# Modulated projection, top-2 routing and capacity-limited expert feed-forward with residual

A Trainium2 kernel in raw Bass, and a series of changes to it. Each change is traced through the code, then its result is given.

The kernel modulates 16 groups of 512 tokens on TensorE, turns the results back into rows with router logits, and on VectorE picks two experts per token and a slot for each choice. GpSimd scatters the rows into `slot_rows`, where every expert owns a region of `ROWS_E` = 3072 rows. SP fills the unused slots of each expert with rows from `empty_sb`, then loads blocks of 384 rows into `xg`. TensorE, ScalarE and VectorE run each block through two split-precision products with a gelu between them, and GpSimd adds the gated result into `out`, which already holds a copy of `x`. `plan` gives SP, TensorE, ScalarE and VectorE the same block range per expert and GpSimd the total, `holes` gives SP the fill counts, and semaphores such as `plan_step`, `holes_ready` and `block_loaded` order the work.

## The inputs

The reference program's inputs, by name, type and shape:

~~~text
x: float32 [128, 64, 256]
cond_1024: float32 [128, 256]
L0_cond_weight: float32 [256, 256]
L0_ffn_wr: float32 [8, 256]
L0_ffn_w1: float32 [8, 256, 1024]
L0_ffn_b1: float32 [8, 1024]
L0_ffn_w2: float32 [8, 1024, 256]
L0_ffn_b2: float32 [8, 256]
~~~

## The kernel

This version passes the check below.

~~~python
from contextlib import ExitStack
import numpy as np
import concourse.bass as bass
from concourse import mybir
F32 = mybir.dt.float32
F32R = mybir.dt.float32r
BF16 = mybir.dt.bfloat16
I32 = mybir.dt.int32
ALU = mybir.AluOpType
ACT = mybir.ActivationFunctionType
AX_X = mybir.AxisListType.X
P = 128
B, S, D = 128, 64, 256
E, F, TOP_K = 8, 1024, 2
T = B * S
CAP = max(8, int(max(1, T * TOP_K // E) * 1.25))
KC = D // P
FC = F // P
EPS = 1e-8
TILES = 4
ROWS = TILES * P
GROUPS = T // ROWS
GB = ROWS // S
PAIR = 2
SETS = GROUPS // PAIR
TS = PAIR * TILES
X_RING = 4
ROW_RING = 5
SET_ROWS = 16 * TOP_K * TS
GATE_AT = P
UPPER_AT = P + E
ID_AT = 2 * P + E
ROW = 272
SUBS = 3
SLOTS = SUBS * P
BLOCKS = -(-CAP // SLOTS)
EARLY = 4
LEAST = 5
ROWS_E = (BLOCKS + 1) * SLOTS
SLOT_ROWS = (E + 2) * ROWS_E
RING = 4
H_BANKS = 3
OPEN = 2
assert ROWS == 512 and T % (4 * ROWS) == 0 and BLOCKS < 16 and LEAST * SLOTS <= CAP
WCOLS = KC * F
PIECE = 512
PIECES = 2 * WCOLS // PIECE
PAD = SUBS * P
NO_SLOT = float(1 << 16)
BIG = 3.0e38
assert SLOT_ROWS < NO_SLOT
def build(nc, x, x_t, cond_t, w, wr_t, w1, b1_t, w2, b2, ident, tri, expert_low, slot_base, token_ids,
          block_consts, spare_ids, plan_consts, out):
    slot_rows = nc.dram_tensor("slot_rows", [SLOT_ROWS, ROW], F32, kind="Internal").ap()
    x_cols = x_t.rearrange("(k p) (g n) -> g p k n", p=P, n=ROWS)
    x_copy = x.rearrange("b s d -> (b s d)").rearrange("(g q r) -> g q r", g=GROUPS, q=16)
    out_copy = out[0:T, :].rearrange("t d -> (t d)").rearrange("(g q r) -> g q r", g=GROUPS, q=16)
    w1_rows = w1.rearrange("e (k p) f -> e p k f", p=P)
    w2_rows = w2.rearrange("e (c p) d -> e p c d", p=P)
    with ExitStack() as ctx:
        def sb(name, shape, dt=F32):
            return ctx.enter_context(nc.sbuf_tensor("sb_" + name, shape, dt))
        def sem(name):
            return ctx.enter_context(nc.semaphore(name))
        bank = [ctx.enter_context(nc.psum_tensor(f"bank{i}", [P, 512], F32)) for i in range(8)]
        back_sb = sb("back", [P, 2 * (P + E)])
        ident_sb = back_sb[:, 0:P]
        tri_f = sb("tri_f", [P, P])
        tri_sb = sb("tri", [P, P], BF16)
        ones_sb = sb("ones", [P, P], BF16)
        low_sb = sb("expert_low", [P, E])
        base_sb = sb("slot_base", [P, E])
        ids_sb = sb("ids", [P, T // P], I32)
        w_sb = sb("w", [P, KC, D])
        wsq_sb = sb("wsq", [P, KC, D])
        b1_sb = sb("b1", [P, E * FC])
        b2_sb = sb("b2", [P, E * D])
        warm_sb = sb("warm", [P, 1])
        b1_now = [sb(f"b1_now{u}", [P, FC]) for u in range(2)]
        empty_sb = sb("empty", [P, SUBS, ROW])
        plan_sb = sb("plan_consts", [P, BLOCKS + (E + 1) * E])
        block_sb = sb("block_consts", [P, EARLY])
        spare_sb = sb("spare_ids", [P, SUBS], I32)
        steps_e = sb("steps_e", [P, E, BLOCKS])
        count_e = sb("count_e", [P, E + 1])
        sums_e = sb("sums_e", [P, E + 1, E])
        before_e = sb("before_e", [P, E + 1])
        plan = sb("plan", [P, E + 1], I32)
        late_sb = sb("late", [P, EARLY, SETS - 1])
        need_f = sb("need_f", [P, EARLY])
        need = sb("need", [P, EARLY], I32)
        filled_e = sb("filled_e", [P, E])
        full_e = sb("full_e", [P, E])
        part_e = sb("part_e", [P, E + 1])
        holes = sb("holes", [P, E + 1], I32)
        ys_t = sb("ys_t", [P, KC, B])
        ysq_t = sb("ysq_t", [P, KC, B])
        var_t = sb("var_t", [P, KC * B])
        root_t = sb("root_t", [P, KC * B])
        tmp_t = sb("tmp_t", [P, KC * B])
        d_t = sb("d_t", [P, KC, B])
        x_in = [sb(f"x{i}", [P, KC, ROWS]) for i in range(X_RING)]
        hid_t = [sb(f"hid_t{i}", [P, KC, ROWS]) for i in range(2)]
        rows = [sb(f"rows{i}", [P, TS, ROW]) for i in range(ROW_RING)]
        RE = [P, TS, E]
        rest = sb("rest", RE)
        hit = sb("hit", RE)
        first = sb("first", RE)
        second = sb("second", RE)
        mask = sb("mask", RE, BF16)
        of_set = sb("of_set", [P, E], BF16)
        before = sb("before", [P, E], BF16)
        slot_e = sb("slot_e", RE)
        over = sb("over", RE)
        top = sb("top", [P, 2, TS])
        low = sb("low", [P, 2, TS])
        gap = sb("gap", [P, TS])
        ratio = sb("ratio", [P, TS])
        gate = sb("gate", [P, 2, TS])
        picked = sb("picked", [P, 2, TS, E])
        weighed = sb("weighed", [P, 2, TS, E])
        slots = [sb(f"slots{i}", [P, 2, TS], I32) for i in range(ROW_RING)]
        w_raw = sb("w_raw", [P, 2 * WCOLS])
        w_hi = [sb(f"w_hi{u}", [P, 2 * WCOLS], F32R) for u in range(2)]
        w_lo = [sb(f"w_lo{u}", [P, 2 * WCOLS], F32R) for u in range(2)]
        xg = sb("xg", [P, SUBS, ROW])
        gates = sb("gates", [P, SUBS, E])
        ids_now = sb("ids_now", [P, SUBS], I32)
        XT = KC * SLOTS
        xt_hi = sb("xt_hi", [P, XT], F32R)
        xt_lo = sb("xt_lo", [P, XT], F32R)
        h_raw = [sb(f"h_raw{i}", [P, SLOTS]) for i in range(RING)]
        h_hi = [sb(f"h_hi{i}", [P, SLOTS], F32R) for i in range(RING)]
        h_lo = [sb(f"h_lo{i}", [P, SLOTS], F32R) for i in range(RING)]
        x_flat = [x_in[j][:, :, :].rearrange("p k n -> p (k n)") for j in range(EARLY)]
        y_early = [[x_flat[j][:, s * D:(s + 1) * D] for s in range(SUBS)] for j in range(EARLY)]
        y_later = [sb(f"y{s}", [P, D])[:, :] for s in range(SUBS)]
        add_early = [sb(f"add_early{j}", [P, SUBS], I32) for j in range(EARLY)]
        add_later = sb("add_later", [P, SUBS], I32)
        cond_in = sem("cond_in")
        w_in = sem("w_in")
        const_in = sem("const_in")
        late_in = sem("late_in")
        set_dve = sem("set_dve")
        empty_ready = sem("empty_ready")
        slots_zero = sem("slots_zero")
        holes_ready = sem("holes_ready")
        filled = sem("filled")
        set_pe = sem("set_pe")
        set_act = sem("set_act")
        w_loaded = sem("w_loaded")
        x_loaded = [sem(f"x_loaded{i}") for i in range(X_RING)]
        xs_ready = sem("xs_ready")
        m_done = sem("m_done")
        hid_ready = sem("hid_ready")
        back_done = sem("back_done")
        row_copied = sem("row_copied")
        step = sem("step")
        gap_ready = sem("gap_ready")
        ratio_ready = sem("ratio_ready")
        mask_ready = sem("mask_ready")
        counted = sem("counted")
        pos_done = sem("pos_done")
        list_ready = sem("list_ready")
        placed = [sem(f"placed{u}") for u in range(2)]
        need_ready = sem("need_ready")
        totals_read = sem("totals_read")
        plan_step = sem("plan_step")
        plan_ready = sem("plan_ready")
        out_written = sem("out_written")
        pool_paced = sem("pool_paced")
        sp_paced = sem("sp_paced")
        bias_now = sem("bias_now")
        block_loaded = sem("block_loaded")
        t_done = sem("t_done")
        meta_done = sem("meta_done")
        w_hi_done = sem("w_hi_done")
        w_lo_done = sem("w_lo_done")
        xt_hi_done = sem("xt_hi_done")
        xt_ready = sem("xt_ready")
        h_open = sem("h_open")
        gelu_done = sem("gelu_done")
        h_ready = sem("h_ready")
        y_done = sem("y_done")
        y_read = sem("y_read")
        y_ready = sem("y_ready")
        added = sem("added")
        y_free = sem("y_free")
        CONSTS = 9
        LATE = 3
        SPLIT_AT = (2, 3, 4, 5)
        assert PIECES == 2 * len(SPLIT_AT)
        m_bank = [[bank[0], bank[1]], [bank[2], bank[3]]]
        back_bank = [bank[4], bank[5], bank[6]]
        pos_bank = bank[7]
        COUNT_AT = TS * E
        EARLY_AT = COUNT_AT + E
        x_bank = [bank[0], bank[1]]
        y_bank = [bank[2], bank[3], bank[7]]
        h_bank = [bank[4], bank[5], bank[6]]
        out_filled = 16 * (SUBS + GROUPS)
        def sets_placed(s):
            return SET_ROWS * (s // 2 + 1)
        def plan_of(eng, e):
            both = eng.value_load(plan[0:1, bass.ds(e, 1)], min_val=0)
            before = both // 16
            return before, before + both % 16 + LEAST
        def all_blocks(eng):
            return eng.value_load(plan[0:1, E:E + 1], min_val=16 * E * LEAST) // 16
        block = ctx.enter_context(nc.Block())
        @block.sync
        def _(sp):
            def load_x(g):
                sp.dma_start(x_in[g % X_RING][:, :, :], x_cols[g, :, :, :]).then_inc(x_loaded[g % X_RING], 16)
            def copy_x(g):
                sp.dma_start(out_copy[g, :, :], x_copy[g, :, :]).then_inc(out_written, 16)
            def load_weights(e):
                sp.dma_start(w_raw[:, 0:WCOLS].rearrange("p (k f) -> p k f", k=KC),
                             w1_rows[e, :, :, :]).then_inc(w_loaded, 16)
                sp.dma_start(w_raw[:, WCOLS:2 * WCOLS].rearrange("p (c d) -> p c d", c=FC),
                             w2_rows[e, :, :, :]).then_inc(w_loaded, 16)
            def rows_at(first):
                return slot_rows[bass.ds(first, SLOTS), :].rearrange("(s p) c -> p s c", p=P)
            def block_rows(e, j):
                return rows_at(e * ROWS_E + j * SLOTS)
            load_x(0)
            sp.dma_start(w_sb[:, :, :], w.rearrange("(k p) o -> p k o", p=P)).then_inc(w_in, 16)
            for g in range(1, X_RING):
                load_x(g)
            sp.wait_ge(set_dve, 1)
            for s in range(SUBS):
                sp.dma_start(out[T + s * P:T + (s + 1) * P, :], empty_sb[:, s, 0:D]).then_inc(out_written, 16)
            load_weights(0)
            for g in range(X_RING, GROUPS):
                sp.wait_ge(m_done, KC * (g - X_RING + 1))
                load_x(g)
                if g == X_RING + 2:
                    for tile, src in ((plan_sb, plan_consts), (b1_sb, b1_t),
                                      (b2_sb, b2.rearrange("e d -> (e d)").partition_broadcast(P))):
                        sp.dma_start(tile[:, :], src).then_inc(late_in, 16)
                if g == X_RING:
                    sp.wait_ge(empty_ready, 1)
                    sp.dma_start(block_rows(0, 0), empty_sb[:, :, :]).then_inc(slots_zero, 16)
                if g >= GROUPS // 2:
                    copy_x(g - GROUPS // 2)
            sp.wait_ge(w_lo_done, PIECES)
            load_weights(1)
            def load_block(e, j, b):
                sp.wait_ge(t_done, b)
                sp.sem_inc(sp_paced)
                sp.wait_ge(meta_done, b)
                sp.sem_inc(sp_paced)
                sp.dma_start(xg[:, :, :], block_rows(e, j)).then_inc(block_loaded, 16)
            def fill_holes(e):
                both = sp.value_load(holes[0:1, e:e + 1], min_val=1, max_val=CAP * 8 + LEAST)
                with sp.Fori(0, both % 8) as i:
                    sp.dma_start(rows_at(e * ROWS_E + both // 8 + i * SLOTS), empty_sb[:, :, :]).then_inc(filled, 16)
                return both % 8
            sp.wait_ge(need_ready, 1)
            for j in range(EARLY):
                sets = sp.value_load(need[0:1, j:j + 1], min_val=2, max_val=SETS)
                sp.wait_ge(placed[0], (sets + 1) // 2 * SET_ROWS)
                sp.sem_inc(sp_paced)
                sp.wait_ge(placed[1], sets // 2 * SET_ROWS)
                sp.sem_inc(sp_paced)
                if j > 0:
                    sp.wait_ge(t_done, j)
                    sp.wait_ge(meta_done, j)
                sp.dma_start(xg[:, :, :], block_rows(0, j)).then_inc(block_loaded, 16)
                if j == 0:
                    sp.sem_inc(filled, 16)
                    sp.wait_ge(holes_ready, 1)
                    n_holes = fill_holes(0)
                    sp.wait_ge(filled, n_holes * 16 + 16)
                    sp.sem_inc(sp_paced)
                else:
                    for e in range(3 * j - 2, min(3 * j + 1, E)):
                        fill_holes(e)
                for g in range(GROUPS // 2 + 2 * j, GROUPS // 2 + 2 * j + 2):
                    copy_x(g)
            n_holes = sp.value_load(holes[0:1, E:E + 1], min_val=E, max_val=E * LEAST)
            sp.wait_ge(filled, n_holes * 16 + 16)
            sp.sem_inc(sp_paced)
            for s in range(SETS - 2, SETS):
                sp.wait_ge(placed[s % 2], sets_placed(s))
            sp.wait_ge(plan_ready, 1)
            _, end = plan_of(sp, 0)
            with sp.Fori(EARLY, end) as b:
                load_block(0, b, b)
            sp.wait_ge(w_lo_done, PIECES * 2)
            load_weights(2)
            with sp.Fori(1, E - 2) as e:
                start, end = plan_of(sp, e)
                with sp.Fori(start, end) as b:
                    load_block(e, b - start, b)
                sp.wait_ge(w_lo_done, PIECES * (e + 2))
                load_weights(e + 2)
            with sp.Fori(E - 2, E) as e:
                start, end = plan_of(sp, e)
                with sp.Fori(start, end) as b:
                    load_block(e, b - start, b)
            n_all = all_blocks(sp)
            sp.wait_ge(added, n_all * (16 * SUBS))
            sp.sem_inc(sp_paced)
        @block.gpsimd
        def _(pool):
            for s in range(SETS):
                if s >= 2:
                    pool.wait_ge(placed[s % 2], sets_placed(s - 2))
                else:
                    pool.wait_ge(slots_zero, 16)
                pool.wait_ge(list_ready, s + 1)
                for j in range(TS):
                    for c in range(TOP_K):
                        pool.indirect_dma_start(
                            slot_rows, bass.IndirectOffsetOnAxis(slots[s % ROW_RING][:, c, j:j + 1], axis=0),
                            rows[s % ROW_RING][:, j, :], None, bounds_check=SLOT_ROWS - 1, oob_is_err=False,
                        ).then_inc(placed[s % 2], 16)
            pool.sem_inc(y_free, EARLY * SUBS + 1)
            pool.wait_ge(out_written, out_filled)
            def add_block(y, ids, b):
                for s in range(SUBS):
                    pool.wait_ge(y_ready, b * SUBS + (s + 1))
                    pool.sem_inc(pool_paced)
                    pool.indirect_dma_start(
                        out, bass.IndirectOffsetOnAxis(ids[:, s:s + 1], axis=0),
                        y[s], None, compute_op=ALU.add,
                    ).then_inc(added, 16)
                pool.wait_ge(added, b * (16 * SUBS) + 16 * SUBS)
            for j in range(EARLY):
                add_block(y_early[j], add_early[j], j)
            pool.wait_ge(plan_ready, 1)
            n_all = all_blocks(pool)
            with pool.Fori(EARLY, n_all) as b:
                add_block(y_later, add_later, b)
                pool.sem_inc(y_free, SUBS)
        @block.tensor
        def _(pe):
            pe.wait_ge(set_dve, 4)
            for o in range(KC):
                for k in range(KC):
                    last = pe.matmul(bank[7][:, o * B:(o + 1) * B], wsq_sb[:, k, o * P:(o + 1) * P],
                                     ysq_t[:, k, :], start=(k == 0), stop=(k == KC - 1))
            last.then_inc(set_pe, 1)
            def modulate(g):
                pe.wait_ge(xs_ready, KC * (g + 1))
                for o in range(KC):
                    if g >= 2:
                        pe.wait_ge(hid_ready, KC * (g - 2) + o + 1)
                    for k in range(KC):
                        mm = pe.matmul(m_bank[g % 2][o][:, :], w_sb[:, k, o * P:(o + 1) * P],
                                       x_in[g % X_RING][:, k, :], start=(k == 0), stop=(k == KC - 1))
                    mm.then_inc(m_done, 1)
            def turn_back(g):
                pe.wait_ge(hid_ready, KC * (g + 1))
                for j in range(TILES):
                    t = g * TILES + j
                    tile = back_bank[t % 3]
                    if t >= 3:
                        pe.wait_ge(row_copied, t - 2)
                    pe.matmul(tile[:, 0:P + E], hid_t[g % 2][:, 0, j * P:(j + 1) * P], back_sb[:, 0:P + E],
                              start=True, stop=True)
                    pe.matmul(tile[:, P:2 * P + E], hid_t[g % 2][:, 1, j * P:(j + 1) * P],
                              back_sb[:, P + E:2 * (P + E)], start=False, stop=True,
                              skip_group_check=True).then_inc(back_done, 1)
            def positions(s):
                pe.wait_ge(mask_ready, s + 1)
                if s > 0:
                    pe.wait_ge(counted, s)
                if s == SETS - 1:
                    for j in range(TS):
                        pe.matmul(pos_bank[:, COUNT_AT:COUNT_AT + E], ones_sb[:, :], mask[:, j, :],
                                  start=(j == 0), stop=False)
                    pe.matmul(pos_bank[:, COUNT_AT:COUNT_AT + E], ones_sb[:, :], before[:, :], start=False, stop=True)
                elif s > 0:
                    col = pos_bank[:, EARLY_AT + s - 1:EARLY_AT + s]
                    pe.matmul(col, ones_sb[:, :], before[:, 0:1], start=True, stop=True)
                if s == SETS - 2:
                    col = pos_bank[:, EARLY_AT + s:EARLY_AT + s + 1]
                    for j in range(TS):
                        pe.matmul(col, ones_sb[:, :], mask[:, j, 0:1], start=(j == 0), stop=False)
                    pe.matmul(col, ones_sb[:, :], before[:, 0:1], start=False, stop=True)
                pe.matmul(pos_bank[:, 0:TS * E], tri_sb[:, :], mask[:, :, :].rearrange("p j e -> p (j e)"),
                          start=True, stop=False)
                for j in range(1, TS):
                    pe.matmul(pos_bank[:, j * E:TS * E], ones_sb[:, :],
                              mask[:, 0:TS - j, :].rearrange("p j e -> p (j e)"), start=False, stop=False)
                pe.matmul(pos_bank[:, 0:TS * E].rearrange("p (j e) -> p j e", e=E), ones_sb[:, :],
                          before[:, :].unsqueeze(1).to_broadcast(RE), start=False, stop=True).then_inc(pos_done, 1)
            pe.wait_ge(w_in, 16)
            pe.wait_ge(const_in, 16 * CONSTS)
            modulate(0)
            for g in range(1, GROUPS):
                modulate(g)
                if g >= 3 and g % 2 == 1:
                    positions((g - 3) // 2)
                turn_back(g - 1)
            turn_back(GROUPS - 1)
            def transpose_block():
                for k in range(KC):
                    for s in range(SUBS):
                        mm = pe.transpose(x_bank[k][:, s * P:(s + 1) * P],
                                          xg[:, s, k * UPPER_AT:k * UPPER_AT + P], ident_sb)
                mm.then_inc(t_done, 1)
            def first_product(u, f):
                h = h_bank[f % H_BANKS][:, 0:SLOTS]
                for k in range(KC):
                    cols = slice(k * F + f * P, k * F + (f + 1) * P)
                    rows = slice(k * SLOTS, (k + 1) * SLOTS)
                    pe.matmul(h, w_hi[u][:, cols], xt_hi[:, rows], start=(k == 0), stop=False)
                    pe.matmul(h, w_hi[u][:, cols], xt_lo[:, rows], start=False, stop=False)
                    mm = pe.matmul(h, w_lo[u][:, cols], xt_hi[:, rows], start=False, stop=(k == KC - 1))
                mm.then_inc(h_open, 1)
            def second_product(u, f):
                cols = slice(WCOLS + f * D, WCOLS + (f + 1) * D)
                for s in range(SUBS):
                    hi = h_hi[f % RING][:, s * P:(s + 1) * P]
                    lo = h_lo[f % RING][:, s * P:(s + 1) * P]
                    y = y_bank[s][:, 0:D]
                    pe.matmul(y, hi, w_hi[u][:, cols], start=(f == 0), stop=False)
                    pe.matmul(y, hi, w_lo[u][:, cols], start=False, stop=False)
                    mm = pe.matmul(y, lo, w_hi[u][:, cols], start=False, stop=(f == FC - 1))
                    if f == FC - 1:
                        mm.then_inc(y_done, 1)
            def bank_read(b, f):
                pe.wait_ge(gelu_done, b * FC + (f + 1))
            def chunk_split(b, f):
                pe.wait_ge(h_ready, b * FC + (f + 1))
            TURN = 3
            def one_block(u, u_next, b, weights=None):
                first_product(u, 2)
                for f in range(3, FC):
                    bank_read(b, f - 3)
                    first_product(u, f)
                    if f == 3:
                        pe.wait_ge(y_read, b * SUBS + SUBS)
                    if f - 3 == TURN and u_next is not None:
                        pe.wait_ge(block_loaded, b * 16 + 32)
                        transpose_block()
                    chunk_split(b, f - 3)
                    second_product(u, f - 3)
                chunk_split(b, FC - 3)
                second_product(u, FC - 3)
                if u_next is not None:
                    if weights is not None:
                        pe.wait_ge(w_lo_done, weights)
                    pe.wait_ge(xt_ready, b * KC + 2 * KC)
                    bank_read(b, FC - 2)
                    first_product(u_next, 0)
                chunk_split(b, FC - 2)
                second_product(u, FC - 2)
                if u_next is not None:
                    bank_read(b, FC - 1)
                    first_product(u_next, 1)
                chunk_split(b, FC - 1)
                second_product(u, FC - 1)
            pe.wait_ge(block_loaded, 16)
            transpose_block()
            positions(SETS - 1)
            pe.wait_ge(w_lo_done, PIECES)
            pe.wait_ge(xt_ready, KC)
            pe.wait_ge(row_copied, GROUPS * TILES)
            for f in range(OPEN):
                first_product(0, f)
            pe.wait_ge(plan_ready, 1)
            def expert(u, e, start, end):
                with pe.Fori(start, end - 1) as b:
                    one_block(u, u, b)
                if e is None:
                    one_block(u, None, end - 1)
                else:
                    one_block(u, 1 - u, end - 1, PIECES * (e + 2))
            _, end = plan_of(pe, 0)
            expert(0, 0, 0, end)
            with pe.Fori(0, E // 2 - 1) as pair:
                for u in (1, 0):
                    e = pair * 2 + (2 - u)
                    start, end = plan_of(pe, e)
                    expert(u, e, start, end)
            start, end = plan_of(pe, E - 1)
            expert(1, None, start, end)
        @block.scalar
        def _(act):
            act.dma_start(ys_t[:, :, :], cond_t.rearrange("(k p) b -> p k b", p=P)).then_inc(cond_in, 16)
            for at in (0, P + 2 * E):
                act.dma_start(back_sb[:, at:at + P], ident).then_inc(const_in, 16)
            act.dma_start(back_sb[:, P:P + 2 * E].rearrange("p (k e) -> p k e", e=E),
                          wr_t.rearrange("(k p) e -> p k e", p=P)).then_inc(const_in, 16)
            for tile, src in ((low_sb, expert_low), (tri_f, tri), (base_sb, slot_base), (ids_sb, token_ids),
                              (block_sb, block_consts), (spare_sb, spare_ids)):
                act.dma_start(tile[:, :], src).then_inc(const_in, 16)
            act.wait_ge(set_dve, 5)
            act.activation(root_t[:, :], var_t[:, :], ACT.Sqrt).then_inc(set_act, 1)
            def split_piece(u, i, n_loaded):
                if i == 0:
                    act.wait_ge(w_loaded, n_loaded)
                cols = slice(i * PIECE, (i + 1) * PIECE)
                act.copy(w_hi[u][:, cols], w_raw[:, cols]).then_inc(w_hi_done, 1)
            def copy_back(g):
                s = g // PAIR
                if g % PAIR == 0 and s >= ROW_RING:
                    act.wait_ge(placed[(s - ROW_RING) % 2], sets_placed(s - ROW_RING))
                for j in range(TILES):
                    t = g * TILES + j
                    act.wait_ge(back_done, t + 1)
                    act.copy(rows[s % ROW_RING][:, t % TS, 0:2 * P + E],
                             back_bank[t % 3][:, 0:2 * P + E]).then_inc(row_copied, 1)
            def odds(s):
                act.wait_ge(gap_ready, s + 1)
                act.activation(ratio[:, :], gap[:, :], ACT.Exp).then_inc(ratio_ready, 1)
            for g in range(GROUPS):
                copy_back(g)
                if g % 2 == 0 and g >= 2:
                    odds(g // 2 - 1)
                if 2 <= g < 2 + PIECES:
                    split_piece(0, g - 2, 32)
            def split_rows(b):
                act.wait_ge(t_done, b + 1)
                for k in range(KC):
                    act.copy(xt_hi[:, k * SLOTS:(k + 1) * SLOTS], x_bank[k][:, 0:SLOTS]).then_inc(xt_hi_done, 1)
            split_rows(0)
            odds(SETS - 1)
            act.wait_ge(late_in, 16 * LATE)
            act.activation(warm_sb[:, :], empty_sb[:, 0, 0:1], ACT.Gelu_apprx_tanh)
            def gelu(u, b, f):
                act.wait_ge(h_open, b * FC + (f + 1))
                for h in (h_raw, h_hi):
                    ins = act.activation(h[f % RING][:, :], h_bank[f % H_BANKS][:, 0:SLOTS], ACT.Gelu_apprx_tanh,
                                         bias=b1_now[u][:, f:f + 1])
                ins.then_inc(gelu_done, 1)
            def one_block(u, e, b, piece0, last=False):
                for f in range(FC):
                    gelu(u, b, f)
                    if f == 6 and not last:
                        act.wait_ge(h_open, b * FC + FC)
                        split_rows(b + 1)
                    if piece0 is not None and f in SPLIT_AT:
                        split_piece(1 - u, piece0 + SPLIT_AT.index(f), 32 * (e + 2))
            def bias(u, e):
                act.copy(b1_now[u][:, :], b1_sb[:, bass.ds(e * FC, FC)]).then_inc(bias_now, 1)
                act.wait_ge(bias_now, e + 1)
            def expert(u, e, start, end):
                for j in range(2):
                    one_block(u, e, start + j, j * len(SPLIT_AT))
                with act.Fori(start + 2, end) as b:
                    one_block(u, e, b, None)
            bias(0, 0)
            act.wait_ge(plan_ready, 1)
            _, end = plan_of(act, 0)
            expert(0, 0, 0, end)
            with act.Fori(0, E // 2 - 1) as pair:
                for u in (1, 0):
                    e = pair * 2 + (2 - u)
                    bias(u, e)
                    start, end = plan_of(act, e)
                    expert(u, e, start, end)
            bias(1, E - 1)
            start, end = plan_of(act, E - 1)
            with act.Fori(start, end - 1) as b:
                one_block(1, E - 1, b, None)
            one_block(1, E - 1, end - 1, None, last=True)
        @block.vector
        def _(dve):
            def by_batch(tile, k, g):
                return tile[:, k, g * GB:(g + 1) * GB].unsqueeze(2).to_broadcast([P, GB, S])
            dve.memset(empty_sb[:, :, :], 0.0).then_inc(set_dve, 1)
            dve.memset(ones_sb[:, :], 1.0)
            dve.memset(before[:, :], 0.0)
            for r in rows:
                dve.memset(r[:, :, ID_AT + 1:ROW], 0.0)
            scale = 1.0 / float(np.sqrt(np.float32(D)))
            ys_flat = ys_t[:, :, :].rearrange("p k b -> p (k b)")
            ysq_flat = ysq_t[:, :, :].rearrange("p k b -> p (k b)")
            d_flat = d_t[:, :, :].rearrange("p k b -> p (k b)")
            dve.wait_ge(cond_in, 16)
            dve.tensor_scalar(ys_flat, ys_flat, scale, None, ALU.mult).then_inc(set_dve, 1)
            dve.wait_ge(set_dve, 2)
            dve.tensor_tensor(ysq_flat, ys_flat, ys_flat, ALU.mult).then_inc(set_dve, 1)
            def scale_x(g):
                tile = x_in[g % X_RING]
                dve.wait_ge(x_loaded[g % X_RING], 16 * (g // X_RING + 1))
                for k in range(KC):
                    cols = tile[:, k, :].rearrange("p (b s) -> p b s", s=S)
                    dve.tensor_tensor(cols, cols, by_batch(ys_t, k, g), ALU.mult).then_inc(xs_ready, 1)
            scale_x(0)
            dve.wait_ge(w_in, 16)
            dve.tensor_tensor(wsq_sb[:, :, :], w_sb[:, :, :], w_sb[:, :, :], ALU.mult).then_inc(set_dve, 1)
            scale_x(1)
            dve.wait_ge(set_pe, 1)
            dve.tensor_scalar(var_t[:, :], bank[7][:, 0:KC * B], EPS, None, ALU.add).then_inc(set_dve, 1)
            dve.wait_ge(set_act, 1)
            dve.reciprocal(root_t[:, :], root_t[:, :]).then_inc(set_dve, 1)
            dve.wait_ge(set_dve, 6)
            dve.tensor_tensor(tmp_t[:, :], root_t[:, :], root_t[:, :], ALU.mult).then_inc(set_dve, 1)
            dve.wait_ge(set_dve, 7)
            dve.tensor_tensor(tmp_t[:, :], tmp_t[:, :], var_t[:, :], ALU.mult).then_inc(set_dve, 1)
            dve.wait_ge(set_dve, 8)
            dve.tensor_scalar(tmp_t[:, :], tmp_t[:, :], -0.5, 1.5, ALU.mult, ALU.add).then_inc(set_dve, 1)
            dve.wait_ge(set_dve, 9)
            dve.tensor_tensor(d_flat, tmp_t[:, :], root_t[:, :], ALU.mult).then_inc(set_dve, 1)
            dve.wait_ge(const_in, 16 * CONSTS)
            dve.tensor_copy(tri_sb[:, :], tri_f[:, :]).then_inc(set_dve, 1)
            dve.tensor_copy(empty_sb.bitcast(I32)[:, :, ID_AT], spare_sb[:, :]).then_inc(empty_ready, 1)
            dve.wait_ge(set_dve, 11)
            def split_piece(u, i, count):
                cols = slice(i * PIECE, (i + 1) * PIECE)
                dve.wait_ge(w_hi_done, count)
                dve.tensor_tensor(w_lo[u][:, cols], w_raw[:, cols], w_hi[u][:, cols].bitcast(F32),
                                  ALU.subtract).then_inc(w_lo_done, 1)
            low3 = low_sb[:, :].unsqueeze(1).to_broadcast(RE)
            base3 = base_sb[:, :].unsqueeze(1).to_broadcast(RE)
            def over_e(a):
                return a.unsqueeze(2).to_broadcast(RE)
            def whole(make, *args):
                with nc.allow_low_precision(reason="whole numbers below 2**24"):
                    return make(*args)
            count = [0]
            def mark(ins):
                count[0] += 1
                ins.then_inc(step, 1)
                return count[0]
            def after(n):
                dve.wait_ge(step, n)
            def scale_hidden(g):
                if g >= 2:
                    dve.wait_ge(back_done, TILES * (g - 1))
                for o in range(KC):
                    dve.wait_ge(m_done, KC * g + (o + 1))
                    dve.tensor_tensor(hid_t[g % 2][:, o, :].rearrange("p (b s) -> p b s", s=S),
                                      m_bank[g % 2][o][:, :].rearrange("p (b s) -> p b s", s=S),
                                      by_batch(d_t, o, g), ALU.mult).then_inc(hid_ready, 1)
            def choose(s):
                dve.wait_ge(row_copied, TS * (s + 1))
                logits = rows[s % ROW_RING][:, :, GATE_AT:GATE_AT + E]
                after(mark(dve.tensor_reduce(top[:, 0, :], logits, AX_X, ALU.max)))
                after(mark(dve.tensor_tensor(hit[:, :, :], logits, over_e(top[:, 0, :]), ALU.is_equal)))
                after(mark(dve.tensor_tensor(hit[:, :, :], hit[:, :, :], low3, ALU.mult)))
                after(mark(dve.tensor_reduce(low[:, 0, :], hit[:, :, :], AX_X, ALU.min)))
                after(mark(dve.tensor_tensor(first[:, :, :], low3, over_e(low[:, 0, :]), ALU.is_equal)))
                after(mark(dve.scalar_tensor_tensor(rest[:, :, :], first[:, :, :], -BIG, logits,
                                                    ALU.mult, ALU.add)))
                after(mark(dve.tensor_reduce(top[:, 1, :], rest[:, :, :], AX_X, ALU.max)))
                n = mark(dve.tensor_tensor(hit[:, :, :], rest[:, :, :], over_e(top[:, 1, :]), ALU.is_equal))
                dve.tensor_tensor(gap[:, :], top[:, 1, :], top[:, 0, :], ALU.subtract).then_inc(gap_ready, 1)
                after(n)
                after(mark(dve.tensor_tensor(hit[:, :, :], hit[:, :, :], low3, ALU.mult)))
                after(mark(dve.tensor_reduce(low[:, 1, :], hit[:, :, :], AX_X, ALU.min)))
                after(mark(dve.tensor_tensor(second[:, :, :], low3, over_e(low[:, 1, :]), ALU.is_equal)))
                dve.tensor_tensor(mask[:, :, :], first[:, :, :], second[:, :, :], ALU.add).then_inc(mask_ready, 1)
            def find_slots(s):
                dve.wait_ge(pos_done, s + 1)
                pos = pos_bank[:, 0:TS * E].rearrange("p (j e) -> p j e", e=E)
                dve.tensor_scalar(over[:, :, :], pos, float(CAP), NO_SLOT, ALU.is_gt, ALU.mult)
                return mark(dve.tensor_tensor(slot_e[:, :, :], pos, base3, ALU.add))
            def list_set(s, found):
                r = rows[s % ROW_RING]
                if s >= ROW_RING:
                    dve.wait_ge(placed[(s - ROW_RING) % 2], sets_placed(s - ROW_RING))
                dve.wait_ge(ratio_ready, s + 1)
                m = mark(dve.tensor_scalar(gate[:, 1, :], ratio[:, :], 1.0, None, ALU.add))
                if s < SETS - 1:
                    k = mark(whole(dve.tensor_reduce, of_set[:, :],
                                   mask[:, :, :].rearrange("p j e -> p e j"), AX_X, ALU.add))
                after(found)
                n = mark(dve.tensor_tensor(slot_e[:, :, :], slot_e[:, :, :], over[:, :, :], ALU.add))
                after(m)
                m = mark(dve.reciprocal(gate[:, 0, :], gate[:, 1, :]))
                dve.tensor_copy(r.bitcast(I32)[:, :, ID_AT], ids_sb[:, s * TS:(s + 1) * TS])
                after(n)
                dve.tensor_tensor(picked[:, 0, :, :], first[:, :, :], slot_e[:, :, :], ALU.mult)
                n = mark(dve.tensor_tensor(picked[:, 1, :, :], second[:, :, :], slot_e[:, :, :], ALU.mult))
                if s < SETS - 1:
                    after(k)
                    dve.tensor_tensor(before[:, :], before[:, :], of_set[:, :], ALU.add).then_inc(counted, 1)
                after(m)
                m = mark(dve.tensor_tensor(gate[:, 1, :], gate[:, 0, :], ratio[:, :], ALU.mult))
                dve.tensor_tensor(weighed[:, 0, :, :], first[:, :, :], over_e(gate[:, 0, :]), ALU.mult)
                after(n)
                whole(dve.tensor_reduce, slots[s % ROW_RING][:, :, :], picked[:, :, :, :], AX_X, ALU.add)
                after(m)
                after(mark(dve.tensor_tensor(weighed[:, 1, :, :], second[:, :, :], over_e(gate[:, 1, :]), ALU.mult)))
                dve.tensor_tensor(r[:, :, GATE_AT:GATE_AT + E], weighed[:, 0, :, :], weighed[:, 1, :, :],
                                  ALU.add).then_inc(list_ready, 1)
            def early_needs():
                early = pos_bank[:, EARLY_AT:EARLY_AT + SETS - 1].unsqueeze(1).to_broadcast([P, EARLY, SETS - 1])
                wanted = block_sb[:, :].unsqueeze(2).to_broadcast([P, EARLY, SETS - 1])
                after(mark(dve.tensor_tensor(late_sb[:, :, :], wanted, early, ALU.is_gt)))
                after(mark(dve.tensor_reduce(need_f[:, :], late_sb[:, :, :], AX_X, ALU.add)))
                whole(dve.tensor_scalar, need[:, :], need_f[:, :], 1.0, 2.0, ALU.add, ALU.max).then_inc(need_ready, 1)
            for g in range(GROUPS):
                s = g // 2 - 1
                scale_hidden(g)
                if g + 2 < GROUPS:
                    scale_x(g + 2)
                if g % 2 == 0 and g >= 2:
                    choose(s)
                if g % 2 == 1 and g >= 3:
                    found = find_slots(s)
                    if s == SETS - 2:
                        early_needs()
                    list_set(s, found)
                if 3 <= g < 3 + PIECES:
                    split_piece(0, g - 3, g - 2)
            def split_rows(b):
                for k in range(KC):
                    rows_k = slice(k * SLOTS, (k + 1) * SLOTS)
                    dve.wait_ge(xt_hi_done, b * KC + (k + 1))
                    dve.tensor_tensor(xt_lo[:, rows_k], x_bank[k][:, 0:SLOTS], xt_hi[:, rows_k].bitcast(F32),
                                      ALU.subtract).then_inc(xt_ready, 1)
            def take_meta(b):
                dve.wait_ge(block_loaded, b * 16 + 16)
                dve.tensor_copy(gates[:, :, :], xg[:, :, GATE_AT:GATE_AT + E])
                dve.tensor_copy(ids_now[:, :], xg.bitcast(I32)[:, :, ID_AT]).then_inc(meta_done, 1)
            choose(SETS - 1)
            split_rows(0)
            take_meta(0)
            found = find_slots(SETS - 1)
            dve.wait_ge(late_in, 16 * LATE)
            totals = pos_bank[:, COUNT_AT:COUNT_AT + E]
            dve.tensor_scalar(filled_e[:, :], totals, float(CAP), None, ALU.min).then_inc(plan_step, 1)
            dve.tensor_tensor(steps_e[:, :, :], totals.unsqueeze(2).to_broadcast([P, E, BLOCKS]),
                              plan_sb[:, 0:BLOCKS].unsqueeze(1).to_broadcast([P, E, BLOCKS]),
                              ALU.is_gt).then_inc(plan_step, 1)
            dve.wait_ge(plan_step, 2)
            dve.tensor_reduce(count_e[:, 0:E], steps_e[:, :, :], AX_X, ALU.add)
            dve.memset(count_e[:, E:E + 1], 0.0).then_inc(plan_step, 1)
            dve.wait_ge(plan_step, 3)
            dve.tensor_scalar(count_e[:, 0:E], count_e[:, 0:E], float(LEAST), None, ALU.max).then_inc(plan_step, 1)
            dve.wait_ge(plan_step, 4)
            dve.tensor_tensor(sums_e[:, :, :], count_e[:, 0:E].unsqueeze(1).to_broadcast([P, E + 1, E]),
                              plan_sb[:, BLOCKS:].rearrange("p (a e) -> p a e", e=E),
                              ALU.mult).then_inc(plan_step, 1)
            dve.wait_ge(plan_step, 5)
            dve.tensor_reduce(before_e[:, :], sums_e[:, :, :], AX_X, ALU.add).then_inc(plan_step, 1)
            dve.tensor_scalar(count_e[:, 0:E], count_e[:, 0:E], -float(LEAST), None, ALU.add).then_inc(plan_step, 1)
            dve.wait_ge(plan_step, 7)
            whole(dve.scalar_tensor_tensor, plan[:, 0:E + 1], before_e[:, :], 16.0, count_e[:, :],
                  ALU.mult, ALU.add).then_inc(plan_ready, 1)
            def list_holes():
                dve.tensor_scalar(full_e[:, :], filled_e[:, :], 0.5 - SLOTS, None, ALU.add).then_inc(plan_step, 1)
                dve.wait_ge(plan_step, 8)
                dve.tensor_tensor(steps_e[:, :, :], full_e[:, :].unsqueeze(2).to_broadcast([P, E, BLOCKS]),
                                  plan_sb[:, 0:BLOCKS].unsqueeze(1).to_broadcast([P, E, BLOCKS]),
                                  ALU.is_gt).then_inc(plan_step, 1)
                dve.wait_ge(plan_step, 9)
                dve.tensor_reduce(full_e[:, :], steps_e[:, :, :], AX_X, ALU.add).then_inc(plan_step, 1)
                dve.wait_ge(plan_step, 10)
                dve.scalar_tensor_tensor(part_e[:, 0:E], count_e[:, 0:E], float(LEAST), full_e[:, :],
                                         ALU.add, ALU.subtract).then_inc(plan_step, 1)
                dve.wait_ge(plan_step, 11)
                dve.tensor_scalar(part_e[:, 0:E], part_e[:, 0:E], 1.0, None, ALU.max).then_inc(plan_step, 1)
                dve.wait_ge(plan_step, 12)
                dve.tensor_reduce(part_e[:, E:E + 1], part_e[:, 0:E], AX_X, ALU.add).then_inc(plan_step, 1)
                dve.wait_ge(plan_step, 13)
                whole(dve.tensor_copy, holes[:, E:E + 1], part_e[:, E:E + 1])
                whole(dve.scalar_tensor_tensor, holes[:, 0:E], filled_e[:, :], 8.0, part_e[:, 0:E],
                      ALU.mult, ALU.add).then_inc(holes_ready, 1)
            def split_chunk(b, f):
                dve.wait_ge(gelu_done, b * FC + (f + 1))
                dve.tensor_tensor(h_lo[f % RING][:, :], h_raw[f % RING][:, :],
                                  h_hi[f % RING][:, :].bitcast(F32), ALU.subtract).then_inc(h_ready, 1)
            list_holes()
            list_set(SETS - 1, found)
            dve.sem_inc(y_read, SUBS)
            for f in range(2):
                split_chunk(0, f)
            def one_block(u, e, b, piece0, y, ids, early=False, last=False):
                for f in range(2, FC):
                    split_chunk(b, f)
                    if f == 6 and not last:
                        split_rows(b + 1)
                    if piece0 is not None and f in SPLIT_AT:
                        i = piece0 + SPLIT_AT.index(f)
                        split_piece(1 - u, i, PIECES * (e + 1) + (i + 1))
                if not last:
                    split_chunk(b + 1, 0)
                if not early:
                    dve.wait_ge(y_free, b * SUBS + 1)
                dve.wait_ge(meta_done, b + 1)
                dve.tensor_copy(ids[:, :], ids_now[:, :])
                for s in range(SUBS):
                    dve.wait_ge(y_done, b * SUBS + (s + 1))
                    dve.tensor_tensor(y[s], y_bank[s][:, 0:D], b2_sb[:, bass.ds(e * D, D)],
                                      ALU.add).then_inc(y_read, 1)
                if not last:
                    split_chunk(b + 1, 1)
                for s in range(SUBS):
                    dve.wait_ge(y_read, b * SUBS + (SUBS + s + 1))
                    dve.tensor_scalar(y[s], y[s], gates[:, s, bass.ds(e, 1)],
                                      None, ALU.mult).then_inc(y_ready, 1)
                if not last:
                    dve.wait_ge(y_ready, b * SUBS + SUBS)
                    take_meta(b + 1)
            def expert(u, e, start, end):
                for j in range(2):
                    one_block(u, e, start + j, j * len(SPLIT_AT), y_later, add_later)
                with dve.Fori(start + 2, end) as b:
                    one_block(u, e, b, None, y_later, add_later)
            _, end = plan_of(dve, 0)
            for j in range(EARLY):
                one_block(0, 0, j, j * len(SPLIT_AT) if j < 2 else None, y_early[j], add_early[j], early=True)
            with dve.Fori(EARLY, end) as b:
                one_block(0, 0, b, None, y_later, add_later)
            with dve.Fori(0, E // 2 - 1) as pair:
                for u in (1, 0):
                    e = pair * 2 + (2 - u)
                    start, end = plan_of(dve, e)
                    expert(u, e, start, end)
            start, end = plan_of(dve, E - 1)
            with dve.Fori(start, end - 1) as b:
                one_block(1, E - 1, b, None, y_later, add_later)
            one_block(1, E - 1, end - 1, None, y_later, add_later, last=True)
def constants():
    p = np.arange(P)
    more_than = np.arange(BLOCKS) * SLOTS
    earlier = np.arange(E)[None, :] < np.arange(E + 1)[:, None]
    return {
        "ident": np.eye(P, dtype=np.float32),
        "tri": (p[:, None] <= p[None, :]).astype(np.float32),
        "expert_low": np.tile(np.arange(E, dtype=np.float32) - E, (P, 1)),
        "slot_base": np.tile(np.arange(E, dtype=np.float32) * ROWS_E - 1, (P, 1)),
        "token_ids": (np.arange(T // P, dtype=np.int32)[None, :] * P + p[:, None].astype(np.int32)),
        "block_consts": np.tile(np.arange(1, EARLY + 1, dtype=np.float32) * SLOTS, (P, 1)),
        "spare_ids": (T + P * np.arange(SUBS)[None, :] + p[:, None]).astype(np.int32),
        "plan_consts": np.tile(np.concatenate([more_than, earlier.ravel()]).astype(np.float32), (P, 1)),
    }
def kernel(x, cond_1024, L0_cond_weight, L0_ffn_wr, L0_ffn_w1, L0_ffn_b1, L0_ffn_w2, L0_ffn_b2):
    import concourse.bacc as bacc
    from concourse.bass_utils import run_bass_kernel_spmd
    arrays = {
        "x": x,
        "x_t": np.asarray(x).reshape(T, D).T,
        "cond_t": np.asarray(cond_1024).T,
        "w": L0_cond_weight,
        "wr_t": np.asarray(L0_ffn_wr).T,
        "w1": L0_ffn_w1,
        "b1_t": np.asarray(L0_ffn_b1).reshape(E, FC, P).transpose(2, 0, 1).reshape(P, E * FC),
        "w2": L0_ffn_w2,
        "b2": L0_ffn_b2,
        **constants(),
    }
    arrays = {f"in_{k}": np.ascontiguousarray(v) for k, v in arrays.items()}
    nc = bacc.Bacc("TRN2", target_bir_lowering=False, num_devices=1)
    args = [nc.dram_tensor(k, v.shape, mybir.dt.from_np(v.dtype), kind="ExternalInput").ap()
            for k, v in arrays.items()]
    out = nc.dram_tensor("out_rows", (T + PAD, D), F32, kind="ExternalOutput").ap()
    build(nc, *args, out)
    r = run_bass_kernel_spmd(nc, [arrays], core_ids=[0])
    return r.results[0]["out_rows"][:T].reshape(B, S, D)
~~~

## The check

Each version is built for the chip and then run in the instruction-level simulator with its race detector on. The run must end, and the outputs must be finite and agree with the reference within bounds. A version can fail by a data race (a PSUM bank conflict among them), a semaphore race, a deadlock, NaN or inf, wrong values, a read of memory that it has not written, or a refusal by the build. The simulator fills memory that was never written with NaN and refuses most reads of bytes that still belong to an earlier tile.

## Change 1, to the kernel above

~~~diff
--- before.py
+++ after.py
@@ -35,7 +35,7 @@
 SLOTS = SUBS * P
 BLOCKS = -(-CAP // SLOTS)
 EARLY = 4
-LEAST = 5
+LEAST = 4
 ROWS_E = (BLOCKS + 1) * SLOTS
 SLOT_ROWS = (E + 2) * ROWS_E
 RING = 4
@@ -252,7 +252,7 @@
                 sp.sem_inc(sp_paced)
                 sp.dma_start(xg[:, :, :], block_rows(e, j)).then_inc(block_loaded, 16)
             def fill_holes(e):
-                both = sp.value_load(holes[0:1, e:e + 1], min_val=1, max_val=CAP * 8 + LEAST)
+                both = sp.value_load(holes[0:1, e:e + 1], min_val=0, max_val=CAP * 8 + LEAST)
                 with sp.Fori(0, both % 8) as i:
                     sp.dma_start(rows_at(e * ROWS_E + both // 8 + i * SLOTS), empty_sb[:, :, :]).then_inc(filled, 16)
                 return both % 8
@@ -278,7 +278,7 @@
                         fill_holes(e)
                 for g in range(GROUPS // 2 + 2 * j, GROUPS // 2 + 2 * j + 2):
                     copy_x(g)
-            n_holes = sp.value_load(holes[0:1, E:E + 1], min_val=E, max_val=E * LEAST)
+            n_holes = sp.value_load(holes[0:1, E:E + 1], min_val=0, max_val=E * LEAST)
             sp.wait_ge(filled, n_holes * 16 + 16)
             sp.sem_inc(sp_paced)
             for s in range(SETS - 2, SETS):
@@ -738,17 +738,15 @@
                   ALU.mult, ALU.add).then_inc(plan_ready, 1)
             def list_holes():
                 dve.tensor_scalar(full_e[:, :], filled_e[:, :], 0.5 - SLOTS, None, ALU.add).then_inc(plan_step, 1)
-                dve.wait_ge(plan_step, 8)
+                dve.tensor_scalar(count_e[:, 0:E], count_e[:, 0:E], float(LEAST), None, ALU.add).then_inc(plan_step, 1)
+                dve.wait_ge(plan_step, 9)
                 dve.tensor_tensor(steps_e[:, :, :], full_e[:, :].unsqueeze(2).to_broadcast([P, E, BLOCKS]),
                                   plan_sb[:, 0:BLOCKS].unsqueeze(1).to_broadcast([P, E, BLOCKS]),
                                   ALU.is_gt).then_inc(plan_step, 1)
-                dve.wait_ge(plan_step, 9)
+                dve.wait_ge(plan_step, 10)
                 dve.tensor_reduce(full_e[:, :], steps_e[:, :, :], AX_X, ALU.add).then_inc(plan_step, 1)
-                dve.wait_ge(plan_step, 10)
-                dve.scalar_tensor_tensor(part_e[:, 0:E], count_e[:, 0:E], float(LEAST), full_e[:, :],
-                                         ALU.add, ALU.subtract).then_inc(plan_step, 1)
                 dve.wait_ge(plan_step, 11)
-                dve.tensor_scalar(part_e[:, 0:E], part_e[:, 0:E], 1.0, None, ALU.max).then_inc(plan_step, 1)
+                dve.tensor_tensor(part_e[:, 0:E], count_e[:, 0:E], full_e[:, :], ALU.subtract).then_inc(plan_step, 1)
                 dve.wait_ge(plan_step, 12)
                 dve.tensor_reduce(part_e[:, E:E + 1], part_e[:, 0:E], AX_X, ALU.add).then_inc(plan_step, 1)
                 dve.wait_ge(plan_step, 13)
~~~

The change lowers LEAST to 4, removes the clamp of part_e to one, relaxes two min_val bounds to 0, and adds LEAST back into count_e in place. Two things are to be checked: whether each plan_step wait in list_holes covers the writes its next instruction reads, and whether every engine's loops agree on the blocks when expert 0 has exactly EARLY of them.

`plan` is written by a `scalar_tensor_tensor` that waits for `plan_step` 7, reads all nine columns of `count_e` and posts `plan_ready`. The next two VectorE instructions carry no wait: one writes `full_e` and posts 8, and the new `tensor_scalar` overwrites columns 0 to 7 of `count_e` in place. The wait for 7 settles the value it reads. Nothing orders its write behind the `plan` read, since VectorE never awaits `plan_ready` and `dve.wait_ge(plan_step, 9)` stands after the write. That is an unsynchronized write after a read on `count_e`.

The Trainium skill's TensorE page calls VectorE's queue strict FIFO, and the `full_e` instruction lies between, so on a chip the read should come first; it is the check's ordering rule that is broken.

With four blocks for expert 0, TensorE runs three plus one, ScalarE two plus two. These two agree, but the race on `count_e` remains.

Verdict: it fails with a data race.

Result: the version failed with a data race.

~~~text
RaceCondition: Single-core race (core 0)
WRITE(sb_count_e) without proper synchronization with prior op READ(sb_count_e) which is DVE instruction #318, but this WRITE is only synchronized with DVE instructions through #317.
Prior Instruction I-4512 : DVE TensorScalarPtr wait:S[plan_step]>=7 out=[dt.int32@sb_plan_set:[[9, 128], [1, 9]]] in=[dt.float32@sb_before_e_set:[[9, 128], [1, 9]], 16, dt.float32@sb_count_e_set:[[9, 128], [1, 9]]] op0=AluOpType.mult reverse0=False op1=AluOpType.add reverse1=False apply_transpose=False is_tensor_scalar_addr=False is_scalar_tensor_tensor=True is_tensor_tensor_scan=False negate_second_output=False  update:S[plan_ready]++1
[cut]
~~~

## Change 2, to the kernel above

~~~diff
--- before.py
+++ after.py
@@ -35,7 +35,7 @@
 SLOTS = SUBS * P
 BLOCKS = -(-CAP // SLOTS)
 EARLY = 4
-LEAST = 5
+LEAST = 4
 ROWS_E = (BLOCKS + 1) * SLOTS
 SLOT_ROWS = (E + 2) * ROWS_E
 RING = 4
@@ -252,7 +252,7 @@
                 sp.sem_inc(sp_paced)
                 sp.dma_start(xg[:, :, :], block_rows(e, j)).then_inc(block_loaded, 16)
             def fill_holes(e):
-                both = sp.value_load(holes[0:1, e:e + 1], min_val=1, max_val=CAP * 8 + LEAST)
+                both = sp.value_load(holes[0:1, e:e + 1], min_val=0, max_val=CAP * 8 + LEAST)
                 with sp.Fori(0, both % 8) as i:
                     sp.dma_start(rows_at(e * ROWS_E + both // 8 + i * SLOTS), empty_sb[:, :, :]).then_inc(filled, 16)
                 return both % 8
@@ -278,7 +278,7 @@
                         fill_holes(e)
                 for g in range(GROUPS // 2 + 2 * j, GROUPS // 2 + 2 * j + 2):
                     copy_x(g)
-            n_holes = sp.value_load(holes[0:1, E:E + 1], min_val=E, max_val=E * LEAST)
+            n_holes = sp.value_load(holes[0:1, E:E + 1], min_val=0, max_val=E * LEAST)
             sp.wait_ge(filled, n_holes * 16 + 16)
             sp.sem_inc(sp_paced)
             for s in range(SETS - 2, SETS):
@@ -748,10 +748,8 @@
                 dve.scalar_tensor_tensor(part_e[:, 0:E], count_e[:, 0:E], float(LEAST), full_e[:, :],
                                          ALU.add, ALU.subtract).then_inc(plan_step, 1)
                 dve.wait_ge(plan_step, 11)
-                dve.tensor_scalar(part_e[:, 0:E], part_e[:, 0:E], 1.0, None, ALU.max).then_inc(plan_step, 1)
+                dve.tensor_reduce(part_e[:, E:E + 1], part_e[:, 0:E], AX_X, ALU.add).then_inc(plan_step, 1)
                 dve.wait_ge(plan_step, 12)
-                dve.tensor_reduce(part_e[:, E:E + 1], part_e[:, 0:E], AX_X, ALU.add).then_inc(plan_step, 1)
-                dve.wait_ge(plan_step, 13)
                 whole(dve.tensor_copy, holes[:, E:E + 1], part_e[:, E:E + 1])
                 whole(dve.scalar_tensor_tensor, holes[:, 0:E], filled_e[:, :], 8.0, part_e[:, 0:E],
                       ALU.mult, ALU.add).then_inc(holes_ready, 1)
~~~

The change lowers LEAST to 4, removes the clamp of part_e to at least one with its plan_step wait, and relaxes two min_val bounds to 0. Two things are to be checked: whether every slot_rows row gathered into xg is written when part_e is zero, and whether the loops starting at EARLY stay consistent across engines when expert 0 has LEAST blocks.

`full_e` counts the thresholds j * 384 below `filled_e` - 383.5, which is floor(filled / 384). `part_e` is the block count minus that, so it is zero only when `filled_e` is exactly 1536, 1920 or 2304 and equals the count times 384. Every row of those blocks is then a scattered token row with all 272 columns written. Otherwise the fills run from `filled_e` at least to the end of the last block. For zero holes in expert 0, `sp.sem_inc(filled, 16)` alone meets the wait for 16. `part_e` posts `plan_step` 11 and its sum 12, matching the waits.

With four blocks for expert 0, VectorE's four early blocks, TensorE's 3 + 1, ScalarE's 2 + 2 and GpSimd's four all cover blocks 0 to 3. SP's load of block 4 needs `t_done` and `meta_done` at 4, both posted during block 2, and brings `block_loaded` to the 80 that TensorE awaits in block 3. `w_lo_done` reaches 16 in block 1. In blocks 0 to 3 no engine waits on a block that another skips.

Verdict: it passes the check.

Result: the version passed the check.

## Change 3, on top of change 2

This one passes the check and is taken as given; a later change starts from it.

~~~diff
--- before.py
+++ after.py
@@ -278,7 +278,7 @@
                         fill_holes(e)
                 for g in range(GROUPS // 2 + 2 * j, GROUPS // 2 + 2 * j + 2):
                     copy_x(g)
-            n_holes = sp.value_load(holes[0:1, E:E + 1], min_val=0, max_val=E * LEAST)
+            n_holes = sp.value_load(holes[0:1, E:E + 1], min_val=E, max_val=E * LEAST)
             sp.wait_ge(filled, n_holes * 16 + 16)
             sp.sem_inc(sp_paced)
             for s in range(SETS - 2, SETS):
~~~

## Change 4, on top of change 2

~~~diff
--- before.py
+++ after.py
@@ -252,7 +252,7 @@
                 sp.sem_inc(sp_paced)
                 sp.dma_start(xg[:, :, :], block_rows(e, j)).then_inc(block_loaded, 16)
             def fill_holes(e):
-                both = sp.value_load(holes[0:1, e:e + 1], min_val=0, max_val=CAP * 8 + LEAST)
+                both = sp.value_load(holes[0:1, e:e + 1], min_val=1, max_val=CAP * 8 + LEAST)
                 with sp.Fori(0, both % 8) as i:
                     sp.dma_start(rows_at(e * ROWS_E + both // 8 + i * SLOTS), empty_sb[:, :, :]).then_inc(filled, 16)
                 return both % 8
~~~

The change raises the min_val declared for the packed value that fill_holes loads from holes[0:1, e:e + 1] from 0 to 1. Two things are to be checked: whether filled_e * 8 + part_e is at least 1 for every expert without the clamp, and whether the loop over both % 8 still handles a count of zero under this bound.

`holes[:, 0:E]` is `filled_e` times 8 plus `part_e`, and `part_e` is the block count minus floor(filled / 384). The count is at least `LEAST` = 4 and never below that floor, so `part_e` is never negative. An empty expert has floor 0 and `part_e` 4, which packs to 4. An expert with one or more rows packs to at least 8. The largest fill, 2560, has seven blocks and floor 6, so it packs to 20481, under `CAP * 8 + LEAST` = 20484. The declared minimum of 1 holds for every routing.

A count of zero needs `filled_e` at 1536, 1920 or 2304; 1536 packs to 12288, whose remainder by 8 is 0 and whose quotient is 1536. The bound is on the packed value and leaves `both % 8` free to be 0. `fill_holes` then returns 0. For expert 0 the wait becomes `filled` at 16, which `sp.sem_inc(filled, 16)` has already given. No slot lacks data, because 1536 rows fill four blocks of 384 exactly.

Verdict: it passes the check.

Result: the version passed the check.

## Change 5, on top of change 3

~~~diff
--- before.py
+++ after.py
@@ -252,7 +252,7 @@
                 sp.sem_inc(sp_paced)
                 sp.dma_start(xg[:, :, :], block_rows(e, j)).then_inc(block_loaded, 16)
             def fill_holes(e):
-                both = sp.value_load(holes[0:1, e:e + 1], min_val=0, max_val=CAP * 8 + LEAST)
+                both = sp.value_load(holes[0:1, e:e + 1], min_val=1, max_val=CAP * 8 + LEAST)
                 with sp.Fori(0, both % 8) as i:
                     sp.dma_start(rows_at(e * ROWS_E + both // 8 + i * SLOTS), empty_sb[:, :, :]).then_inc(filled, 16)
                 return both % 8
@@ -742,14 +742,13 @@
                 dve.tensor_tensor(steps_e[:, :, :], full_e[:, :].unsqueeze(2).to_broadcast([P, E, BLOCKS]),
                                   plan_sb[:, 0:BLOCKS].unsqueeze(1).to_broadcast([P, E, BLOCKS]),
                                   ALU.is_gt).then_inc(plan_step, 1)
-                dve.wait_ge(plan_step, 9)
+                dve.wait_ge(plan_step, 10)
                 dve.tensor_reduce(full_e[:, :], steps_e[:, :, :], AX_X, ALU.add).then_inc(plan_step, 1)
-                dve.wait_ge(plan_step, 10)
-                dve.scalar_tensor_tensor(part_e[:, 0:E], count_e[:, 0:E], float(LEAST), full_e[:, :],
-                                         ALU.add, ALU.subtract).then_inc(plan_step, 1)
                 dve.wait_ge(plan_step, 11)
+                dve.tensor_tensor(part_e[:, 0:E], count_e[:, 0:E], full_e[:, :], ALU.subtract).then_inc(plan_step, 1)
+                dve.wait_ge(plan_step, 12)
                 dve.tensor_reduce(part_e[:, E:E + 1], part_e[:, 0:E], AX_X, ALU.add).then_inc(plan_step, 1)
-                dve.wait_ge(plan_step, 12)
+                dve.wait_ge(plan_step, 13)
                 whole(dve.tensor_copy, holes[:, E:E + 1], part_e[:, E:E + 1])
                 whole(dve.scalar_tensor_tensor, holes[:, 0:E], filled_e[:, :], 8.0, part_e[:, 0:E],
                       ALU.mult, ALU.add).then_inc(holes_ready, 1)
~~~

The change raises fill_holes' min_val to 1, computes part_e as count_e minus full_e without adding LEAST, and raises the later plan_step waits in list_holes by one. Two things are to be checked: whether count_e holds each expert's whole block count when part_e is computed, and whether enough plan_step increments precede each wait for it to be met.

`count_e` has `LEAST` subtracted in place at `plan_step` 7, and no line here adds it back, so the new `part_e` is four too small. Six blocks and a floor of 5 give 2 - 5 = -3, corrupting both the packed start and the fill count. This second fault is never reached, because an earlier wait stops VectorE.

The seven plan steps, `full_e` and `steps_e` bring `plan_step` to 9. The next instruction, the `tensor_reduce` into `full_e`, now sits behind `dve.wait_ge(plan_step, 10)`, yet the tenth increment is the one it posts itself on completion. Only VectorE posts this semaphore, and its queue is in order, so it stays there.

`holes_ready` is therefore never posted, and SP parks on it after loading block 0. The `dve.sem_inc(y_read, SUBS)` behind `list_holes()` never runs, so TensorE, having opened four chunks of block 0, waits for `y_read` 3. ScalarE, with four gelus done, waits for `h_open` 5, which TensorE cannot post. No engine can release VectorE: the run deadlocks.

Verdict: it deadlocks.

Result: the version deadlocked.

~~~text
DeadlockException: Deadlock detected!
simulate(): machine quiescent with 18 timeline(s) still parked — deadlock:
  core 0 I-131: parked on SemWait { wait: SyncWait { sync_type: semaphore, id: 107, ant_name: Some("holes_ready"), wait_mode: sem_ge_imm, wait_value: Some(1), wait_reg: None }, receive_overhead_ns: 0 }
  core 0 I-1640: parked on SemWait { wait: SyncWait { sync_type: semaphore, id: 149, ant_name: Some("y_read"), wait_mode: sem_ge_reg, wait_value: None, wait_reg: Some("PE_tmp_1637") }, receive_overhead_ns: 12 }
  core 0 I-3307: parked on SemWait { wait: SyncWait { sync_type: semaphore, id: 145, ant_name: Some("h_open"), wait_mode: sem_ge_imm, wait_value: Some(5), wait_reg: None }, receive_overhead_ns: 8 }
[cut]
~~~
